# A change to a kernel

A Trainium2 kernel in Tile for eight cores. Each change is traced through the code before it is run; then its result is given, and at the end why.

## The inputs

From the reference program:

~~~python
kernel_name = 'mk_conv_preact_d2_conv_nhwc256_836ebb'
~~~

The reference program's inputs, by name, type and shape, before any split over the cores:

~~~text
x: bfloat16 [1, 128, 256, 256]
L0_conv_nonbatched_bias: bfloat16 [1, 8, 256, 256]
L0_conv_Wq: bfloat16 [256, 256]
L0_conv_Wk: bfloat16 [256, 256]
L0_conv_Wv: bfloat16 [256, 256]
L0_conv_Wg: bfloat16 [256, 256]
L0_conv_gating_bias: bfloat16 [256]
L0_conv_Wo: bfloat16 [256, 256]
L0_conv_bo: bfloat16 [256]
L1_conv_mask: bfloat16 [1, 128, 256]
L1_conv_nonbatched_bias: bfloat16 [1, 8, 256, 256]
L1_conv_w_qkv: bfloat16 [768, 256]
L1_conv_w_gate: bfloat16 [256, 256]
L1_conv_gating_bias: bfloat16 [256]
L1_conv_w_o: bfloat16 [256, 256]
L1_conv_b_o: bfloat16 [256]
~~~

## The kernel

This version passes the check below. Parts that the changes do not touch are left out, as marked.

~~~python
import numpy as np
import concourse.libnrt as ln
from concourse import mybir
from concourse.kernels.custom_comms.operand import get_peer_info
BF = mybir.dt.bfloat16
F32 = mybir.dt.float32
AF = mybir.ActivationFunctionType
OP = mybir.AluOpType
AX = mybir.AxisListType
GROUPS = [list(range(8))]
SCALE = 32.0 ** -0.5
NROW = 16
NPAIR = 8
NU = 4 * NPAIR
REC_MAX = 2.0**8
REC_MIN = 2.0**-60
BIAS_SQ_MAX = 1600.0
LOGICAL = {a.logical: a for a in (ln.ArmIdentity(k, n=128) for k in range(128))}
def input_shard_spec():
    return {
        "x": (None, ("core_a", "core_b", "hbm"), None, None),
        "L1_conv_mask": (None, ("core_a", "core_b", "hbm"), None),
    }
def col(ap_1d, tile_, nc, eng):
    eng.dma_start(out=tile_, in_=ap_1d.rearrange("(k p) -> p k", p=128))
def kernel(tc, ins, outs):
# ... lines 27 to 33 left out
    ident = cp.tile([128, 128], BF, name="ident")
    grp = cp.tile([128, 128], F32, name="grp")
    ones_bf = cp.tile([128, 1], BF, name="ones_bf")
# ... lines 37 to 40 left out
    ones_r = cp.tile([1, 128], BF, name="ones_r")
    nc.gpsimd.memset(ones_r[:], 1.0)
    ones_f = cp.tile([128, 128], F32, name="ones_f")
    nc.gpsimd.memset(ones_f[:], 1.0)
    x1T = cp.tile([128, 2, NROW * 256], BF, name="x1T")
    expB1 = cp.tile([128, 8, 2, 256], BF, name="expB1")
    W1 = cp.tile([128, 5, 2, 256], BF, name="W1")
    em = cp.tile([128, 2, NROW], F32, name="em")
    bo_b = cp.tile([128, 256], BF, name="bo_b")
    vecs = cp.tile([128, 3, 2], BF, name="vecs")
    gbh = cp.tile([128, 2, 2], F32, name="gbh")
    rec0 = cp.tile([128, NROW * 2, 2, 4], F32, name="rec0")
    rec1 = cp.tile([128, NROW * 2, 2, 4], F32, name="rec1")
    st1 = cp.tile([128, 2, 2, NPAIR + 1], F32, name="st1")
    bmax = cp.tile([128, 4], F32, name="bmax")
    nrm = cp.tile([128, 2, 4], F32, name="nrm")
    l0_cm = tc.sbuf_pool(name="l0", bufs=1)
    lp = l0_cm.__enter__()
    xT = lp.tile([128, 2, NROW * 256], BF, name="xT")
    expB0 = lp.tile([128, 8, 2, 256], BF, name="expB0")
    W0 = lp.tile([128, 5, 2, 256], BF, name="W0")
    st_cm = tc.sbuf_pool(name="st", bufs=1)
    sp = st_cm.__enter__()
    x_nat = sp.tile([128, NROW, 2, 256], BF, name="x_nat")
    wn = sp.tile([128, 2, 5, 2, 256], BF, name="wn")
    bn = sp.tile([128, 2, 8, 2, 256], BF, name="bn")
    mk = sp.tile([NROW, 256], BF, name="mk")
    mke = sp.tile([NROW, 256], BF, name="mke")
    sst = sp.tile([128, 4], F32, name="sst")
    scr = sp.tile([128, 128], F32, name="scr")
# ... lines 71 to 83 left out
    def load_w(l, js=range(5)):
        return [nc.sync.dma_start(out=wn[:, l, j], in_=wsrc[l][j].rearrange("(b p) c -> p b c", p=128)) for j in js]
    def load_b(l, hs=((0, 4), (4, 8))):
        return [
            nc.sync.dma_start(out=bn[:, l, a:b], in_=bsrc[l][0, a:b].rearrange("h (p t) k -> p h t k", t=2)) for a, b in hs
        ]
    load_w(0, (0, 1))
    load_b(0, ((0, 4), (4, 6)))
    bo0 = cp.tile([128, 2], F32, name="bo0")
    psS_cm = tc.psum_pool(name="psS", bufs=2)
    psS = psS_cm.__enter__()
# ... lines 95 to 100 left out
    zero = sp.tile([128, 512], BF, name="zero")
    nc.vector.memset(zero[:], 0.0)
    def warm_pe(n=1):
        warm = psV.tile([128, 512], F32, name="pv")
        for w in range(n):
            nc.tensor.matmul(warm[:], zero[:, 0:128], zero[:], start=True, stop=True)
    warm_pe(8)
    gram2 = psS.tile([128, 2, 2, 256], F32, name="S")
    sums2 = psS.tile([128, 2, 2, 256], F32, name="S")
    gram = [gram2[:, b].rearrange("p a b -> p (a b)") for b in range(2)]
    sums = [sums2[:, b].rearrange("p a b -> p (a b)") for b in range(2)]
    def ppt():
        return psP.tile([128, 512], F32, name="pp")
    def evac(eng, dst, src, scale=None):
        if eng == 0:
            nc.vector.tensor_copy(dst, src) if scale is None else nc.vector.tensor_scalar(dst, src, scale, None, OP.mult)
        else:
            nc.scalar.activation(dst, src, AF.Copy, scale=1.0 if scale is None else scale)
    def x_transposes(p, eng, bank=None):
        tv = (ppt()[:] if bank is None else bank).bitcast(BF).rearrange("p (b c) -> p b c", b=2)
        for b in range(2):
            for i in range(4):
                nc.tensor.transpose(tv[:, b, i * 128 : i * 128 + 128], x_nat[:, 2 * p + i // 2, i % 2, b * 128 : b * 128 + 128], ident[:])
        fin = lambda: evac(eng, xT[:, :, p * 512 : p * 512 + 512], tv)
        return fin() if bank is None else fin
    def prep_w(l, W, j, eng):
        n = min(2, 5 - j)
        tv = ppt()[:].bitcast(BF).rearrange("p (j k e) -> p j k e", j=2, k=2)
        for jj in range(n):
            for k in range(2):
                for b in range(2):
                    nc.tensor.transpose(tv[:, jj, k, b * 128 : b * 128 + 128], wn[:, l, j + jj, b, k * 128 : k * 128 + 128], ident[:])
        evac(eng, W[:, j : j + n], tv[:, 0:n], scale=0.5 if j == 4 else None)
    def prep_b(l, E, h, bank=None):
        tv = (ppt()[:] if bank is None else bank).bitcast(BF).rearrange("p (h k q) -> p h k q", h=2, k=2)
        for hh in range(2):
            for kt in range(2):
                for qt in range(2):
                    nc.tensor.transpose(tv[:, hh, kt, qt * 128 : qt * 128 + 128], bn[:, l, h + hh, qt, kt::2], ident[:])
        fin = lambda: nc.scalar.activation(E[:, h : h + 2], tv, AF.Exp)
        return fin() if bank is None else fin
    bsq = {}
    marks = {}
    def bias_sq(l, hb, after):
        b2 = sp.tile([128, 1024], BF, name=f"b2_{l}{hb}")
        v = bn[:, l, 2 * hb : 2 * hb + 2].rearrange("p h t k -> p (h t k)")
        sq = nc.gpsimd.tensor_tensor(b2[:], v, v, OP.mult)
        if after is not None:
            tc.add_manual_dep(
                sq.ins, after.ins.name, mybir.DependencyInfo(mybir.DependencyClass.Sync, mybir.DependencyReason.DATA), reason="fill the gap"
            )
        bsq[(l, hb)] = b2
    def bias_sq_end(part):
        pt = ppt()
        hbs = (0, 1, 2, 3) if part == 0 else (0, 1, 3)
        for n, hb in enumerate(hbs):
            for c in range(8):
                nc.tensor.matmul(
                    pt[:, n * 8 + c : n * 8 + c + 1], bsq[(part, hb)][:, c * 128 : c * 128 + 128], ones_bf[:], start=True, stop=True
                )
        return lambda: nc.vector.tensor_reduce(bmax[:, part : part + 1], pt[:, 0 : 8 * len(hbs)], AX.X, OP.max)
    def bias_sq_act(l, hb):
        junk = sp.tile([128, 1024], BF, name="b2_act")
        v = bn[:, l, 2 * hb : 2 * hb + 2].rearrange("p h t k -> p (h t k)")
        nc.scalar.activation(junk[:], v, AF.Square, scale=40.0 / 70.0, accum_out=bmax[:, hb : hb + 1])
# ... lines 166 to 173 left out
    late = load_w(0, (2, 3)) + load_b(0, ((6, 8),)) + load_w(0, (4,))
# ... lines 175 to 177 left out
    late.append(nc.sync.dma_start(out=bo_b[:], in_=ins["L1_conv_b_o"][:].unsqueeze(0).to_broadcast([128, 256])))
    late.append(nc.sync.dma_start(out=mk[:], in_=ins["L1_conv_mask"][0]))
    late += load_w(1) + load_b(1)
    for d in late:
        tc.add_manual_dep(
            d.ins, pay_last.ins.name, mybir.DependencyInfo(mybir.DependencyClass.Sync, mybir.DependencyReason.DATA), reason="load order"
        )
    def gather(l, payload):
        allst = cp.tile([128, 8, 4], F32, name=f"allst{l}")
        with tc.collective(replica_groups=GROUPS, shared_outs=[allst[:]], sems=1) as cc:
            cc.remote_dma_broadcast_einops(allst[:], payload, remote_sem=cc.sems[0], repeat="R p f -> S p R f")
            cc.wait_inc(cc.sems[0], 16, acquire=[allst[:]])
        return allst
    def stats(l, allst):
        tot = wk.tile([128, 4], F32, name="tot")
        nc.vector.tensor_reduce(tot[:], allst[:].rearrange("p r f -> p f r"), AX.X, OP.add)
        pt = ppt()
        nc.tensor.matmul(pt[:, 0:4], grp[:], tot[:], start=True, stop=True)
        mv = cp.tile([128, 2], F32, name=f"mv{l}")
        nc.vector.tensor_copy(mv[:], pt[:, 0:2])
        mvs[l] = mv
        var = wk.tile([128, 2], F32, name="var")
        nc.vector.scalar_tensor_tensor(var[:], mv[:], -1.0, mv[:], OP.mult, OP.mult)
        nc.vector.scalar_tensor_tensor(var[:], pt[:, 2:4], 1e-5, var[:], OP.add, OP.add)
        marks["pow"] = nc.gpsimd.tensor_tensor(nrm[:, l, 0:2], var[:], half[:], OP.pow)
    mvs = {}
    half = cp.tile([128, 2], F32, name="half")
    nc.gpsimd.memset(half[:], -0.5)
    allst0 = gather(0, sst[:])
    prep_w(0, W0, 0, 1)
    x_transposes(0, 0)
    spare = [psS.tile([128, 2, 2, 256], F32, name="S")[:].rearrange("p a b c -> p a (b c)") for _ in range(2)]
# ... lines 210 to 216 left out
    evs = [prep_b(0, expB0, 4, spare[1][:, 0]), x_transposes(2, 1, psV.tile([128, 512], F32, name="pv")[:])]
    for f in evs:
        f()
    def vec_prep():
        nc.vector.tensor_scalar(gbh[:, 0], vecs[:, 0], 0.5, None, OP.mult)
        nc.vector.tensor_scalar(gbh[:, 1], vecs[:, 2], 0.5, None, OP.mult)
        nc.vector.tensor_copy(bo0[:], vecs[:, 1])
    def mask_exp():
        m1 = sp.tile([NROW, 256], F32, name="m1")
        nc.vector.tensor_scalar(m1[:], mk[:], -1.0, 1e9, OP.add, OP.mult)
        nc.scalar.activation(mke[:], m1[:], AF.Exp)
    def mask_prep():
        t = ppt()[:].bitcast(BF)
        for kt in range(2):
            nc.tensor.transpose(t[:, kt * 16 : kt * 16 + 16], mke[:, kt::2], ident[0:16, 0:16])
        return lambda: nc.vector.tensor_copy(em[:].rearrange("p k r -> p (k r)"), t[:, 0:32])
    def make_layer(l, src, W, E, rec, finish_pair, extra, tail):
        st = {}
        def get(p):
            return st.setdefault(p, {})
        def xn(p):
            d = get(p)
            d["xn"] = wk.tile([128, 2, 512], BF, name="xn")
            if p == 0:
                for c in (slice(0, 512),):
                    for k in range(2):
                        nc.vector.tensor_scalar(
                            d["xn"][:, k, c], src[:, k, c], mvs[l][:, k : k + 1], nrm[:, l, k : k + 1], OP.subtract, OP.mult
                        )
                nc.vector.scalar_tensor_tensor(nrm[:, l, 2:4], mvs[l][:], -1.0, nrm[:, l, 0:2], OP.mult, OP.mult)
                return
            for k in range(2):
                eng = nc.vector if l == 1 and k == 1 else nc.gpsimd
                marks["xn"] = eng.tensor_scalar(
                    d["xn"][:, k], src[:, k, 512 * p : 512 * p + 512], nrm[:, l, k : k + 1], nrm[:, l, 2 + k : 3 + k], OP.mult, OP.add
                )
        def proj_T(p, j, name, b, c0=0, n=512, eng=0):
            d = get(p)
            if name not in d:
                d[name] = wk.tile([128, 2, 512], BF, name=name)
            t = ppt()
            for k in range(2):
                nc.tensor.matmul(
                    t[:, 0:n], W[:, j, k, b * 128 : b * 128 + 128], d["xn"][:, k, c0 : c0 + n], start=(k == 0), stop=(k == 1)
                )
            dst = d[name][:, b, c0 : c0 + n]
            if j == 3:
                nc.scalar.activation(dst, t[:, 0:n], AF.Tanh, bias=gbh[:, l, b : b + 1], scale=0.5)
            else:
                evac(eng, dst, t[:, 0:n])
        def proj_V(p, half):
            d = get(p)
            if half == 0:
                d["v"] = wk.tile([128, 4, 8, 33], BF, name="v")
                if l == 0:
                    nc.gpsimd.memset(d["v"][:, :, :, 32:33], 1.0)
                else:
                    for r in range(2):
                        nc.vector.tensor_copy(
                            d["v"][:, 2 * r : 2 * r + 2, :, 32], em[:, :, 2 * p + r].unsqueeze(2).to_broadcast([128, 2, 8])
                        )
            t = ppt()
            for tt in range(2):
                for k in range(2):
                    c0 = half * 256 + tt * 128
                    nc.tensor.matmul(t[:, tt * 256 : tt * 256 + 256], d["xn"][:, k, c0 : c0 + 128], W[:, 2, k], start=(k == 0), stop=(k == 1))
            if l == 0:
                evac(
                    1 if half == 0 and p else 0,
                    d["v"][:, 2 * half : 2 * half + 2, :, 0:32],
                    t[:].rearrange("p (t h c) -> p t h c", t=2, h=8),
                )
            else:
                for tt in range(2):
                    dst = d["v"][:, 2 * half + tt, :, 0:32]
                    tv = t[:, tt * 256 : tt * 256 + 256].rearrange("p (h c) -> p h c", h=8)
                    e = em[:, tt, 2 * p + half : 2 * p + half + 1]
                    if half == 0 and p:
                        nc.scalar.activation(dst, tv, AF.Copy, scale=e)
                    else:
                        nc.vector.tensor_scalar(dst, tv, e, None, OP.mult)
        def qk(s):
            p, i = divmod(s, 4)
            row, hg = divmod(i, 2)
            d = get(p)
            S = [psS.tile([128, 2, 2, 256], F32, name="S") for _ in range(2)]
            for kt in range(2):
                for h4 in range(4):
                    a = 32 * h4
                    nc.tensor.matmul(
                        S[h4 // 2][:, h4 % 2, kt],
                        d["k"][a : a + 32, hg, row * 256 + kt * 128 : row * 256 + kt * 128 + 128],
                        d["q"][a : a + 32, hg, row * 256 : row * 256 + 256],
                        start=True,
                        stop=True,
                        tile_position=(a, 0),
                    )
            for half in range(2):
                P = wk.tile([128, 2, 2, 256], BF, name="P", bufs=4)
                nc.scalar.activation(P[:], S[half][:], AF.Exp, scale=SCALE)
                d[("P", i, half)] = P
        def mult_split(s):
            p, i = divmod(s, 4)
            d = get(p)
            P = d.pop(("P", i, 0))
            PB = wk.tile([128, 2, 2, 256], BF, name="PB", bufs=7)
            h0 = (i % 2) * 4
            for h, eng in enumerate((nc.gpsimd, nc.vector)):
                m = eng.tensor_tensor(
                    PB[:, h].rearrange("p b c -> p (b c)"),
                    P[:, h].rearrange("p b c -> p (b c)"),
# ... lines 328 to 333 left out
        def mult(s, half):
            p, i = divmod(s, 4)
            hg = i % 2
            d = get(p)
            P = d.pop(("P", i, half))
            PB = wk.tile([128, 2, 2, 256], BF, name="PB", bufs=7)
            h0 = hg * 4 + half * 2
            eng = nc.gpsimd if half == 0 and 1 <= s else nc.vector
            marks["mult"] = eng.tensor_tensor(
                PB[:].rearrange("p a b c -> p (a b c)"),
                P[:].rearrange("p a b c -> p (a b c)"),
                E[:, h0 : h0 + 2].rearrange("p a b c -> p (a b c)"),
                OP.mult,
            )
            if eng is nc.gpsimd:
                marks["pool_mult"] = marks["mult"]
            d[("PB", i, half)] = PB
        def pv(s, between=None):
            p, i = divmod(s, 4)
            row, hg = divmod(i, 2)
            d = get(p)
            d["pv"] = psV.tile([128, 512], F32, name="pv")[:, 0:264].rearrange("p (t h c) -> p t h c", t=2, h=4)
            for h4 in range(4):
                PB = d[("PB", i, h4 // 2)]
                for qt in range(2):
                    for kt in range(2):
                        nc.tensor.matmul(
                            d["pv"][:, qt, h4],
                            PB[:, h4 % 2, kt, qt * 128 : qt * 128 + 128],
                            d["v"][:, 2 * row + kt, hg * 4 + h4],
                            start=(kt == 0),
                            stop=(kt == 1),
                        )
            rc = rec[:, (2 * p + row) * 2 + hg]
            nc.vector.reciprocal(rc, d["pv"][:, :, :, 32])
            if between:
                between()
            if hg == 0:
                d["w"] = wk.tile([128, 2, 256], BF, name="w")
            nc.vector.tensor_tensor(
                d["w"][:, :, hg * 128 : hg * 128 + 128].rearrange("p t (h c) -> p t h c", h=4),
                d["pv"][:, :, :, 0:32],
                rc.unsqueeze(3).to_broadcast([128, 2, 4, 32]),
                OP.mult,
            )
            if hg == 1:
                d[("w", row)] = d["w"]
        def g1(p):
            d = get(p)
            d["g1"] = wk.tile([128, 2, 512], BF, name="g1")
            nc.vector.tensor_scalar(d["g1"][:], d["g"][:], 1.0, None, OP.add)
        def gate(p, row):
            d = get(p)
            w = d.pop(("w", row))
            wT = ppt()[:].bitcast(BF)[:, 0:512].rearrange("p (b q) -> p b q", b=2)
            for b in range(2):
                for qt in range(2):
                    nc.tensor.transpose(wT[:, b, qt * 128 : qt * 128 + 128], w[:, qt, b * 128 : b * 128 + 128], ident[:])
            if row == 0:
                d["gT"] = wk.tile([128, 2, 512], BF, name="gT")
            nc.vector.tensor_tensor(
                d["gT"][:, :, row * 256 : row * 256 + 256], wT, d["g1"][:, :, row * 256 : row * 256 + 256], OP.mult
            )
        fill = {}
        def build():
            def at(s, f):
                fill.setdefault(s, []).append(f)
            for p in range(NPAIR):
                b = 4 * p
                last = p == NPAIR - 1
                at(b - 3 if p else -1, lambda p=p: xn(p))
                if p == 0:
                    for n, name in enumerate(("q", "k")):
                        for blk, c0, when in ((0, 0, -1), (1, 0, 0), (0, 256, 1), (1, 256, 2)):
                            eng = 0
                            at(when, lambda n=n, name=name, blk=blk, c0=c0, eng=eng: proj_T(0, n, name, blk, c0, 256, eng))
                else:
                    at(b - 2, lambda p=p: proj_T(p, 0, "q", 0))
                    at(b - 2, lambda p=p: proj_T(p, 1, "k", 0, eng=1 if p == 1 else l))
                    at(b - 1, lambda p=p: proj_T(p, 0, "q", 1))
                    at(b - 1, lambda p=p: proj_T(p, 1, "k", 1, eng=int(p == 1 and l == 0)))
                at(b if p else 1, lambda p=p: proj_V(p, 0))
                at(b + 1 if p else 2, lambda p=p: proj_V(p, 1))
                at(b + 1 if p else 2, lambda p=p: proj_T(p, 3, "g", 0))
                at(b + (2 if last else 3), lambda p=p: proj_T(p, 3, "g", 1))
                if not (last and l == 1):
                    at(b + (3 if last else 4), lambda p=p: g1(p))
            for p in range(NPAIR):
                b = 4 * p
                last = p == NPAIR - 1
                fin = finish_pair(p, get)
                if not last:
                    at(b + 4, lambda p=p: gate(p, 0))
                    at(b + 6, lambda p=p: gate(p, 1))
                for k, f in fin:
                    at(k, f)
            for k, f in extra:
                at(k, f)
        def run(lo=-9, hi=999):
            if not fill:
                build()
            for s in range(max(lo, int(min(fill))), min(hi, NU - 1)):
                if s >= 0:
                    qk(s)
                late = 3 <= s <= NU - 4
                if s >= 1 and not late:
                    mult(s - 1, 1)
                for f in fill.get(s - 0.25, []) + fill.get(s, []):
                    f()
                if s >= 0:
                    mult(s, 0)
                for f in fill.get(s + 0.5, []):
                    f()
                if s >= 2:
                    pv(s - 2, (lambda: mult(s - 1, 1)) if late else None)
            if hi < NU:
                return
            assert max(fill) <= NU + 2
            tail(qk, mult, mult_split, pv, gate, g1, get, fill)
        return run
    def fin0(p, get):
        def piece(b, c0, n, idx):
            d = get(p)
            t = ppt()
            for k in range(2):
                nc.tensor.matmul(
                    t[:, 0:n], W0[:, 4, k, b * 128 : b * 128 + 128], d["gT"][:, k, c0 : c0 + n], start=(k == 0), stop=(k == 1)
                )
            dst = slice(512 * p + c0, 512 * p + c0 + n)
            nc.vector.scalar_tensor_tensor(
                x1T[:, b, dst], t[:, 0:n], bo0[:, b : b + 1], xT[:, b, dst], OP.add, OP.add, accum_out=st1[:, 0, b, idx : idx + 1]
            )
        def square(b, c0, n, idx, eng=1):
            sq = lp.tile([128, 512], BF, name=f"sq{eng}")
            src = x1T[:, b, 512 * p + c0 : 512 * p + c0 + n]
            acc = st1[:, 1, b, idx : idx + 1]
            if eng:
                nc.scalar.activation(sq[:, 0:n], src, AF.Square, accum_out=acc)
            else:
                nc.vector.scalar_tensor_tensor(sq[:, 0:n], src, 1.0, src, OP.mult, OP.mult, accum_out=acc)
        b0 = 4 * p
        if p < NPAIR - 1:
            late = p == NPAIR - 2
            return [
                (b0 + (7 if late else 8), lambda: piece(0, 0, 512, p)),
                (b0 + (8 if late else 9), lambda: piece(1, 0, 512, p)),
                (b0 + (8 if late else 10), lambda: square(0, 0, 512, p)),
                (b0 + (9 if late else 12), lambda: square(1, 0, 512, p)),
            ]
        res = []
        for row in range(2):
            for b in range(2):
                res.append((NU + 1 + row, lambda b=b, row=row: piece(b, 256 * row, 256, p + row)))
            if row == 1:
                res.append((NU + 2, lambda: bias_sq_act(1, 2)))
            for b in range(2):
                res.append((NU + 1 + row, lambda b=b, row=row: square(b, 256 * row, 256, p + row, eng=0 if row and b else 1)))
        return res
    extra0 = [
        (0, lambda: prep_w(0, W0, 2, 0)),
        (0, lambda: prep_b(0, expB0, 6)),
        (0, vec_prep),
        (2, lambda: prep_w(0, W0, 4, 1)),
    ]
    extra0 += [(k, lambda i=i: x_transposes(3 + i, 0)) for i, k in enumerate((5, 9, 13, 17, 21))]
    def tail0(qk, mult, mult_split, pv, gate, g1, get, fill):
        last = NU - 1
        def go(k):
            for f in fill.get(k, []):
                f()
        qk(last)
        mult(last - 1, 1)
        pv(last - 2)
        go(last)
        mult_split(last)
        pv(last - 1)
        prep_w(1, W1, 0, 1)
        fill_s = psS.tile([128, 2, 2, 256], F32, name="S")[:, 0].rearrange("p a b -> p (a b)")
        def keep(n):
            for _ in range(n):
                nc.tensor.matmul(fill_s, W0[:, 4, 0, 0:128], W0[:, 0:2, 0], start=True, stop=True)
        keep(3)
        mult(last, 1)
        gate(NPAIR - 1, 0)
        go(last + 1)
        pv(last)
        go(last + 2)
        keep(3)
        gate(NPAIR - 1, 1)
        go(last + 3)
    make_layer(0, xT, W0, expB0, rec0, fin0, extra0, tail0)()
    for l, hb in ((0, 2), (0, 3), (1, 0)):
        bias_sq(l, hb, marks["pool_mult"])
    pay1 = wk.tile([128, 4], F32, name="pay1")
    nc.vector.tensor_reduce(pay1[:], st1[:].rearrange("p a b c -> p (a b) c"), AX.X, OP.add)
    allst1 = gather(1, pay1[:])
    prep_w(1, W1, 2, 0)
    prep_b(1, expB1, 0)
    prep_w(1, W1, 4, 1)
    mask_exp()
    warm_pe(4)
    stats(1, allst1)
    for hb in (1, 3):
        bias_sq(1, hb, marks["pow"])
    spare = psS.tile([128, 2, 2, 256], F32, name="S")[:].rearrange("p a b c -> p a (b c)")
    prep_b(1, expB1, 2)
    evs = [prep_b(1, expB1, 4, spare[:, 0]), prep_b(1, expB1, 6, spare[:, 1])]
    for f in evs:
        f()
    late1 = [
        (-1, lambda: warm_pe(2)),
        (-1, lambda: mask_prep()()),
        (0, lambda: bias_sq_end(0)()),
        (1, lambda: warm_pe(1)),
        (3, lambda: bias_sq_end(1)()),
    ]
    oks = cp.tile([128, 3], F32, name="oks")
    def check(n, rec, a, b):
        rf = rec[:, a:b].rearrange("p a b c -> p (a b c)")
        okc = wk.tile([128, 256], F32, name="okc", bufs=1)
        oc = okc[:, 0 : (b - a) * 8]
        nc.vector.tensor_scalar(oc, rf, REC_MAX, None, OP.is_le)
        nc.vector.scalar_tensor_tensor(oc, rf, REC_MIN, oc, OP.is_ge, OP.mult, accum_out=oks[:, n : n + 1])
    def early_checks():
        check(1, rec1, 0, 24)
        bok = wk.tile([128, 2], F32, name="bok")
        nc.vector.tensor_reduce(bok[:, 0:1], bmax[:, 0:3], AX.X, OP.max)
        nc.vector.tensor_scalar(bok[:, 1:2], bok[:, 0:1], BIAS_SQ_MAX, None, OP.is_le)
        nc.vector.tensor_tensor(oks[:, 0:1], oks[:, 0:1], bok[:, 1:2], OP.mult)
    late1 += [(4, lambda: check(0, rec0, 0, 32)), (26, early_checks)]
    sender = []
    send_flag = []
    tail_o = []
    flag_in = cp.tile([128, 1], F32, name="flag_in")
    flag_all = cp.tile([128, 8, 1], F32, name="flag_all")
    ov = out[0, :, :, :].rearrange("(g r) (p t) c -> p g r t c", r=NROW, t=2)
    chunks = [(2 * i, 0, 2) for i in range(NPAIR - 3)] + [(NROW - 6 + i, 0, 1) for i in range(2)]
    chunks += [(NROW - 4 + r, t, 0) for r in range(4) for t in range(2)]
    FREE = 8
    def fin_piece(p, get, r):
        d = get(p)
        if r == 0:
            d["o"] = wk.tile([128, 1024], BF, name="o", bufs=2)
        t = ppt()
        for tt in range(2):
            c0 = r * 256 + tt * 128
            dst = t[:, tt * 256 : tt * 256 + 256]
            for k in range(2):
                nc.tensor.matmul(dst, d["gT"][:, k, c0 : c0 + 128], W1[:, 4, k], start=(k == 0), stop=False, skip_group_check=True)
            for k in range(2):
                nc.tensor.matmul(
                    dst[:, k * 128 : k * 128 + 128],
                    x1T[:, k, 512 * p + c0 : 512 * p + c0 + 128],
                    ident[:],
                    start=False,
                    stop=(k == 1),
                    skip_group_check=True,
                )
        nc.vector.tensor_tensor(
            d["o"][:, r * 512 : r * 512 + 512].rearrange("p (t c) -> p t c", t=2),
            t[:].rearrange("p (t c) -> p t c", t=2),
            bo_b[:].unsqueeze(1).to_broadcast([128, 2, 256]),
            OP.add,
        )
    def fin1(p, get):
        def piece(r):
            fin_piece(p, get, r)
        b0 = 4 * p
        if p < NPAIR - 3:
            return [
                (b0 + 5, lambda: piece(0)),
                (b0 + 8, lambda: piece(1)),
                (b0 + 9.5, lambda: sender[0](p, get(p)["o"][:])),
            ]
        if p == NPAIR - 1:
            return []
        if p == NPAIR - 3:
            return [
                (b0 + 5, lambda: piece(0)),
                (b0 + 6.5, lambda: sender[0](p, get(p)["o"][:, 0:512])),
                (b0 + 6.75, lambda: piece(1)),
                (b0 + 8, lambda: sender[0](p + 1, get(p)["o"][:, 512:1024])),
            ]
        return [
            (b0 + 5, lambda: piece(0)),
            (b0 + 6, lambda: sender[0](p + 1, get(p)["o"][:, 0:256])),
            (b0 + 6, lambda: sender[0](p + 2, get(p)["o"][:, 256:512])),
        ]
    def out_pre(p, r, t):
        nc.tensor.matmul(
            t.rearrange("p (t c) -> p t c", t=2),
            ones_r[:],
            bo_b[0:1, :].unsqueeze(1).to_broadcast([1, 2, 256]),
            start=True,
            stop=False,
            skip_group_check=True,
        )
        for tt in range(2):
            c0 = 512 * p + r * 256 + tt * 128
            for k in range(2):
                dst = t[:, tt * 256 + k * 128 : tt * 256 + k * 128 + 128]
                nc.tensor.matmul(dst, x1T[:, k, c0 : c0 + 128], ident[:], start=False, stop=False, skip_group_check=True)
    def out_row(d, r, t, o, engs, ci):
        for tt in range(2):
            c0 = r * 256 + tt * 128
            dst = t[:, tt * 256 : tt * 256 + 256]
            for k in range(2):
                nc.tensor.matmul(dst, d["gT"][:, k, c0 : c0 + 128], W1[:, 4, k], start=False, stop=(k == 1), skip_group_check=True)
        for tt in range(2):
            half = slice(256 * tt, 256 * tt + 256)
            evac(engs[tt], o[:, half], t[:, half])
            sender[0](ci + tt, o[:, half])
    def warm_pp(n):
        warm = ppt()
        for w in range(n):
            nc.tensor.matmul(warm[:], W1[:, 4, 0, 0:128], W1[:, 0:2, 0], start=True, stop=True)
    def tail1(qk, mult, mult_split, pv, gate, g1, get, fill):
        last = NU - 1
        p6, p7 = NPAIR - 2, NPAIR - 1
        nch = len(chunks)
        d6, d7 = get(p6), get(p7)
        o14, o15 = [wk.tile([128, 512], BF, name=f"o{r}", bufs=1) for r in (14, 15)]
        tail_o.extend((d6["o"], o14, o15))
        warm_pp(1)
        qk(last)
        mult(last - 1, 1)
        fin_piece(p6, get, 1)
        for t in range(2):
            sender[0](nch - 6 + t, d6["o"][:, 512 + 256 * t : 768 + 256 * t])
        pv(last - 2)
        g1(p7)
        t14 = ppt()[:]
        out_pre(p7, 0, t14)
        mult_split(last)
        gate(p7, 0)
        pv(last - 1)
        t15 = psS.tile([128, 2, 2, 256], F32, name="S")[:, 0].rearrange("p a b -> p (a b)")
        out_pre(p7, 1, t15)
        mult(last, 1)
        out_row(d7, 0, t14, o14, (1, 1), nch - 4)
        pv(last)
        check(2, rec1, 24, 32)
        gate(p7, 1)
        okp = ppt()
        nc.tensor.matmul(okp[:, 0:3], ones_f[:], oks[:], start=True, stop=True)
        oksum = wk.tile([128, 1], F32, name="oksum")
        nc.vector.tensor_reduce(oksum[:], okp[:, 0:3], AX.X, OP.add)
        nc.vector.tensor_scalar(flag_in[:], oksum[:], 128.0 * 512, None, OP.not_equal)
        send_flag[0]()
        out_row(d7, 1, t15, o15, (1, 0), nch - 2)
    layer1 = make_layer(1, x1T, W1, expB1, rec1, fin1, late1, tail1)
    layer1(hi=4)
    ms_cm.__exit__(None, None, None)
    st_cm.__exit__(None, None, None)
    l0_cm.__exit__(None, None, None)
    rv_cm = tc.sbuf_pool(name="rv", bufs=1)
    rv = rv_cm.__enter__()
    recv = [rv.tile([128, 7, n * 512 or 256], BF, name=f"recv{i}") for i, (r0, t0, n) in enumerate(chunks)]
    with tc.collective(
        replica_groups=GROUPS, shared_outs=[t[:] for t in recv] + [flag_all[:]], sems=len(chunks) + 2
    ) as cc:
        def send(i, o):
            r0, t0, n = chunks[i]
            for arm in tc.SwitchCoreId([mybir.EngineType.Pool, mybir.EngineType.SP], n=128):
                r = arm.logical % 8
                base = arm.logical - r
                if r != 0:
                    peer = get_peer_info(arm.pa, LOGICAL[base].pa)
                    cc.remote_dma(
                        recv[i][:, r - 1, :],
                        o,
                        remote_sem=cc.sems[i],
                        pid=peer.peer_pid,
                        routing_id=peer.peer_routing_id,
                        dma_engine_mask=peer.peer_dma_mask,
                        local_sem=cc.sems[len(chunks) + 1] if i >= len(chunks) - FREE else None,
                    )
                    if i == len(chunks) - 1:
                        cc.wait_inc(
                            cc.sems[len(chunks) + 1],
                            FREE * bin(peer.peer_dma_mask).count("1"),
                            acquire_for_writing=[t[:] for t in tail_o],
                            block_collective=True,
                        )
                else:
                    tot = 0
                    for rr in range(1, 8):
                        tot += bin(get_peer_info(LOGICAL[base + rr].pa, arm.pa).peer_dma_mask).count("1")
                    own = ov[:, 0, r0, t0] if n == 0 else ov[:, 0, r0 : r0 + n].rearrange("p r t c -> p r (t c)")
                    nc.sync.dma_start(out=own, in_=o if n == 0 else o.rearrange("p (r f) -> p r f", r=n))
                    cc.wait_inc(cc.sems[i], tot, acquire=[recv[i][:]])
                    if n == 0:
                        nc.sync.dma_start(out=ov[:, 1:8, r0, t0], in_=recv[i][:])
                    for rr in range(n):
                        nc.sync.dma_start(
# ... lines 729 to 734 left out
        ms_cm.__enter__()
        sender.append(send)
        send_flag.append(
            lambda: cc.remote_dma_broadcast_einops(
                flag_all[:], flag_in[:], remote_sem=cc.sems[len(chunks)], repeat="R p f -> S p R f"
# ... lines 740 to 744 left out
    flag_i = cp.tile([1, 1], mybir.dt.int32, name="flag_i")
    nc.vector.tensor_reduce(flag_i[:], flag_all[0:1].rearrange("p r f -> p (r f)"), AX.X, OP.max)
    rv_cm.__exit__(None, None, None)
    for c in (psV_cm, psP_cm, psS_cm, work_cm):
        c.__exit__(None, None, None)
    flag = nc.values_load(flag_i[0:1, 0:1], min_val=0, max_val=1)
    with tc.If(flag != 0):
        safe_path(tc, ins, out[0], dict(ident=ident, grp=grp, ones_bf=ones_bf, bo_b=bo_b, gbh=gbh, nrm=nrm, half=half, wsrc=wsrc, bsrc=bsrc))
    const.__exit__(None, None, None)
def local_stats(nc, x_nat, gram, sums, c, scr, sst):
    for t in range(2 * NROW):
        for b in range(2):
            blk = x_nat[:, t // 2, t % 2, b * 128 : b * 128 + 128]
            nc.tensor.matmul(gram[b][:, 0:128], blk, blk, start=(t == 0), stop=(t == 2 * NROW - 1))
            nc.tensor.matmul(sums[b][:, 0:1], blk, c["ones_bf"][:], start=(t == 0), stop=(t == 2 * NROW - 1))
    for b in range(2):
        nc.vector.tensor_copy(sst[:, b : b + 1], sums[b][:, 0:1])
        nc.vector.scalar_tensor_tensor(
            scr[:], gram[b][:, 0:128], 1.0, c["ident"][:], OP.mult, OP.mult, accum_out=sst[:, 2 + b : 3 + b]
        )
def safe_path(tc, ins, ov, c):
    nc = tc.nc
    ident = c["ident"]
    x = ins["x"]
    with tc.sbuf_pool(name="s_res", bufs=1) as rs:
        xs = rs.tile([128, NROW, 2, 256], BF, name="xs")
        wt = rs.tile([128, 5, 2, 256], BF, name="wt")
        bias = rs.tile([128, 8, 2, 256], BF, name="bias")
        bob = rs.tile([128, 2, 256], BF, name="bob")
        for r in range(NROW):
            nc.sync.dma_start(out=xs[:, r], in_=x[0, r].rearrange("(t p) c -> p t c", p=128))
        for l in range(2):
            if l == 1:
                with tc.psum_pool(name="s_st", bufs=1) as pst:
                    gram = [pst.tile([128, 512], F32, name=f"sg{b}") for b in range(2)]
                    sums = [pst.tile([128, 512], F32, name=f"ss{b}") for b in range(2)]
                    sst = rs.tile([128, 4], F32, name="s_sst")
                    scr = rs.tile([128, 128], F32, name="s_scr")
                    local_stats(nc, xs, gram, sums, c, scr, sst)
                    allst = rs.tile([128, 8, 4], F32, name="s_all")
# ... lines 785 to 787 left out
                    tot = rs.tile([128, 4], F32, name="s_tot")
                    nc.vector.tensor_reduce(tot[:], allst[:].rearrange("p r f -> p f r"), AX.X, OP.add)
                    pt = pst.tile([128, 512], F32, name="s_pt")
                    nc.tensor.matmul(pt[:, 0:4], c["grp"][:], tot[:], start=True, stop=True)
                    mv = rs.tile([128, 2], F32, name="s_mv")
                    nc.vector.tensor_copy(mv[:], pt[:, 0:2])
                    var = rs.tile([128, 2], F32, name="s_var")
                    nc.vector.scalar_tensor_tensor(var[:], mv[:], -1.0, mv[:], OP.mult, OP.mult)
                    nc.vector.scalar_tensor_tensor(var[:], pt[:, 2:4], 1e-5, var[:], OP.add, OP.add)
                    nc.gpsimd.tensor_tensor(c["nrm"][:, 1, 0:2], var[:], c["half"][:], OP.pow)
                    nc.vector.scalar_tensor_tensor(c["nrm"][:, 1, 2:4], mv[:], -1.0, c["nrm"][:, 1, 0:2], OP.mult, OP.mult)
            with tc.sbuf_pool(name=f"s_wk{l}", bufs=2) as sw:
                safe_layer(tc, ins, c, l, rs, sw, xs, wt, bias, bob)
        with tc.sbuf_pool(name="s_rv", bufs=1) as rv:
            recv = rv.tile([128, 7, NROW * 512], BF, name="s_recv")
            tiny = rs.tile([128, 2], F32, name="s_tiny")
            tinyall = rs.tile([128, 8, 2], F32, name="s_tinyall")
# ... lines 805 to 835 left out
def safe_layer(tc, ins, c, l, rs, sw, xs, wt, bias, bob):
    nc = tc.nc
    ident = c["ident"]
    nrm = c["nrm"]
    with tc.psum_pool(name=f"s_ps{l}", bufs=2) as ps, tc.psum_pool(name=f"s_pt{l}", bufs=2) as pst:
        def mm():
            return ps.tile([128, 512], F32, name="s_mm")
        def tr():
            return pst.tile([128, 1024], BF, name="s_tr")
        for j in range(5):
            wn = sw.tile([128, 2, 256], BF, name="s_wn")
            nc.sync.dma_start(out=wn[:], in_=c["wsrc"][l][j].rearrange("(b p) c -> p b c", p=128))
            t = tr()
            for k in range(2):
                for b in range(2):
                    nc.tensor.transpose(t[:, k * 256 + b * 128 : k * 256 + b * 128 + 128], wn[:, b, k * 128 : k * 128 + 128], ident[:])
            nc.vector.tensor_scalar(
                wt[:, j], t[:, 0:512].rearrange("p (k e) -> p k e", k=2), 0.5 if j == 4 else 1.0, None, OP.mult
            )
        nc.sync.dma_start(out=bias[:], in_=c["bsrc"][l][0].rearrange("h (t p) k -> p h t k", p=128))
        bo_src = ins["L0_conv_bo"] if l == 0 else ins["L1_conv_b_o"]
        nc.sync.dma_start(out=bob[:], in_=bo_src[:].unsqueeze(0).unsqueeze(0).to_broadcast([128, 2, 256]))
        for r in range(NROW):
            t = tr()
            for b in range(2):
                for tt in range(2):
                    nc.tensor.transpose(t[:, b * 256 + tt * 128 : b * 256 + tt * 128 + 128], xs[:, r, tt, b * 128 : b * 128 + 128], ident[:])
            xn = sw.tile([128, 2, 256], BF, name="s_xn")
            for b in range(2):
                nc.vector.tensor_scalar(
                    xn[:, b], t[:, b * 256 : b * 256 + 256], nrm[:, l, b : b + 1], nrm[:, l, 2 + b : 3 + b], OP.mult, OP.add
                )
            qkg = []
            for j in (0, 1, 3):
                p = mm()
                for b in range(2):
                    for k in range(2):
                        nc.tensor.matmul(p[:, b * 256 : b * 256 + 256], wt[:, j, k, b * 128 : b * 128 + 128], xn[:, k], start=(k == 0), stop=(k == 1))
                o = sw.tile([128, 2, 256], BF, name=f"s_q{j}")
                for b in range(2):
                    if j == 3:
                        nc.scalar.activation(o[:, b], p[:, b * 256 : b * 256 + 256], AF.Tanh, bias=c["gbh"][:, l, b : b + 1], scale=0.5)
                    else:
                        nc.vector.tensor_copy(o[:, b], p[:, b * 256 : b * 256 + 256])
                qkg.append(o)
            q, k_, g = qkg
            p = mm()
            for tt in range(2):
                for k in range(2):
                    nc.tensor.matmul(p[:, tt * 256 : tt * 256 + 256], xn[:, k, tt * 128 : tt * 128 + 128], wt[:, 2, k], start=(k == 0), stop=(k == 1))
            v = sw.tile([128, 2, 256], BF, name="s_v")
            nc.vector.tensor_copy(v[:], p[:].rearrange("p (t e) -> p t e", t=2))
            if l == 1:
                mk = sw.tile([128, 256], BF, name="s_mk")
                nc.sync.dma_start(out=mk[:], in_=ins["L1_conv_mask"][0, r].unsqueeze(0).to_broadcast([128, 256]))
                mb = sw.tile([128, 256], F32, name="s_mb")
                nc.vector.tensor_scalar(mb[:], mk[:], -1.0, 1e9, OP.add, OP.mult)
            for h in range(8):
                hb, ho = divmod(h, 4)
                a = 32 * ho
                lg = mm()
                lf = sw.tile([128, 2, 256], F32, name="s_lf")
                pr = sw.tile([128, 2, 256], BF, name="s_pr")
                mx = sw.tile([128, 2], F32, name="s_mx")
                sm = sw.tile([128, 2], F32, name="s_sm")
                for qt in range(2):
                    dst = lg[:, qt * 256 : qt * 256 + 256]
                    nc.tensor.matmul(
                        dst, q[a : a + 32, hb, qt * 128 : qt * 128 + 128], k_[a : a + 32, hb], start=True, stop=True, tile_position=(a, 0)
                    )
                    if l == 1:
                        nc.vector.scalar_tensor_tensor(lf[:, qt], dst, SCALE, mb[:], OP.mult, OP.add)
                        nc.vector.tensor_tensor(lf[:, qt], lf[:, qt], bias[:, h, qt], OP.add)
                    else:
                        nc.vector.scalar_tensor_tensor(lf[:, qt], dst, SCALE, bias[:, h, qt], OP.mult, OP.add)
                nc.vector.tensor_reduce(mx[:], lf[:], AX.X, OP.max, negate=True)
                for qt in range(2):
                    nc.scalar.activation(lf[:, qt], lf[:, qt], AF.Exp, bias=mx[:, qt : qt + 1], accum_out=sm[:, qt : qt + 1])
                nc.vector.reciprocal(sm[:], sm[:])
                for qt in range(2):
                    nc.vector.tensor_scalar(pr[:, qt], lf[:, qt], sm[:, qt : qt + 1], None, OP.mult)
                t = tr()
                for kt in range(2):
                    for qt in range(2):
                        nc.tensor.transpose(t[:, kt * 256 + qt * 128 : kt * 256 + qt * 128 + 128], pr[:, qt, kt * 128 : kt * 128 + 128], ident[:])
                pT = sw.tile([128, 2, 256], BF, name="s_pT")
                nc.vector.tensor_copy(pT[:], t[:, 0:512].rearrange("p (k q) -> p k q", k=2))
                w = mm()
                for qt in range(2):
                    for kt in range(2):
                        nc.tensor.matmul(w[:, qt * 32 : qt * 32 + 32], pT[:, kt, qt * 128 : qt * 128 + 128], v[:, kt, h * 32 : h * 32 + 32], start=(kt == 0), stop=(kt == 1))
                if h == 0:
                    wn_ = sw.tile([128, 2, 256], BF, name="s_w")
# ... lines 929 to 933 left out
            gT = sw.tile([128, 2, 256], BF, name="s_gT")
# ... lines 935 to 941 left out
            tmp = sw.tile([128, 2, 256], F32, name="s_tmp")
# ... lines 943 to 945 left out
~~~

## The check

Each version is built for the chip and then run in the instruction-level simulator with its race detector on. The run must end, and the outputs must be finite and agree with the reference within bounds. A version can fail by a data race, a semaphore race, a deadlock, NaN or inf, wrong values, a read of memory that it has not written, or a refusal by the build. The simulator fills memory that was never written with NaN and refuses most reads of bytes that still belong to an earlier tile. Tile gives a tile its slot at its first write; tiles of one tag take their slots in the order in which the code first writes them, while other ready work may be reordered; a deadlock over slots is found when the kernel is built.

## Change 1, to the kernel above

~~~diff
--- before.py
+++ after.py
@@ -472,23 +472,62 @@
             else:
                 nc.vector.scalar_tensor_tensor(sq[:, 0:n], src, 1.0, src, OP.mult, OP.mult, accum_out=acc)
         b0 = 4 * p
-        if p < NPAIR - 1:
-            late = p == NPAIR - 2
-            return [
-                (b0 + (7 if late else 8), lambda: piece(0, 0, 512, p)),
-                (b0 + (8 if late else 9), lambda: piece(1, 0, 512, p)),
-                (b0 + (8 if late else 10), lambda: square(0, 0, 512, p)),
-                (b0 + (9 if late else 12), lambda: square(1, 0, 512, p)),
-            ]
-        res = []
-        for row in range(2):
+        if p == NPAIR - 1:
+            return []
+        if p == NPAIR - 2:
+            return [(b0 + 7, lambda: piece(0, 0, 512, p))]
+        return [
+            (b0 + 8, lambda: piece(0, 0, 512, p)),
+            (b0 + 9, lambda: piece(1, 0, 512, p)),
+            (b0 + 10, lambda: square(0, 0, 512, p)),
+            (b0 + 12, lambda: square(1, 0, 512, p)),
+        ]
+    def square0(p, b):
+        sq = lp.tile([128, 512], BF, name="sq1")
+        nc.scalar.activation(
+            sq[:], x1T[:, b, 512 * p : 512 * p + 512], AF.Square, accum_out=st1[:, 1, b, p : p + 1]
+        )
+    def last_row(row, t, d):
+        c0 = 512 * (NPAIR - 1) + 256 * row
+        idx = NPAIR - 1 + row
+        def pre():
             for b in range(2):
-                res.append((NU + 1 + row, lambda b=b, row=row: piece(b, 256 * row, 256, p + row)))
-            if row == 1:
-                res.append((NU + 2, lambda: bias_sq_act(1, 2)))
+                nc.tensor.matmul(
+                    t[:, b * 256 : b * 256 + 256], ident[:], xT[:, b, c0 : c0 + 256], start=True, stop=False, skip_group_check=True
+                )
+        def mm():
             for b in range(2):
-                res.append((NU + 1 + row, lambda b=b, row=row: square(b, 256 * row, 256, p + row, eng=0 if row and b else 1)))
-        return res
+                for k in range(2):
+                    nc.tensor.matmul(
+                        t[:, b * 256 : b * 256 + 256],
+                        W0[:, 4, k, b * 128 : b * 128 + 128],
+                        d["gT"][:, k, 256 * row : 256 * row + 256],
+                        start=False,
+                        stop=(k == 1),
+                        skip_group_check=True,
+                    )
+        def squares():
+            for b in range(2):
+                sq = lp.tile([128, 512], BF, name="sq1")
+                nc.scalar.activation(
+                    sq[:, 0:256],
+                    t[:, b * 256 : b * 256 + 256],
+                    AF.Square,
+                    bias=bo0[:, b : b + 1],
+                    accum_out=st1[:, 1, b, idx : idx + 1],
+                )
+        def evacs():
+            for b in range(2):
+                nc.vector.scalar_tensor_tensor(
+                    x1T[:, b, c0 : c0 + 256],
+                    t[:, b * 256 : b * 256 + 256],
+                    bo0[:, b : b + 1],
+                    zero[:, 0:256],
+                    OP.add,
+                    OP.add,
+                    accum_out=st1[:, 0, b, idx : idx + 1],
+                )
+        return pre, mm, squares, evacs
     extra0 = [
         (0, lambda: prep_w(0, W0, 2, 0)),
         (0, lambda: prep_b(0, expB0, 6)),
@@ -512,15 +551,36 @@
         def keep(n):
             for _ in range(n):
                 nc.tensor.matmul(fill_s, W0[:, 4, 0, 0:128], W0[:, 0:2, 0], start=True, stop=True)
-        keep(3)
+        p6, d6, d7 = NPAIR - 2, get(NPAIR - 2), get(NPAIR - 1)
+        t0 = ppt()[:]
+        pre0, mm0, sq0, ev0 = last_row(0, t0, d7)
+        pre0()
+        keep(2)
         mult(last, 1)
         gate(NPAIR - 1, 0)
-        go(last + 1)
+        t6 = ppt()
+        for k in range(2):
+            nc.tensor.matmul(t6[:], W0[:, 4, k, 128:256], d6["gT"][:, k, :], start=(k == 0), stop=(k == 1))
+        square0(p6, 0)
         pv(last)
-        go(last + 2)
+        mm0()
+        sq0()
+        dst = slice(512 * p6, 512 * p6 + 512)
+        nc.vector.scalar_tensor_tensor(
+            x1T[:, 1, dst], t6[:], bo0[:, 1:2], xT[:, 1, dst], OP.add, OP.add, accum_out=st1[:, 0, 1, p6 : p6 + 1]
+        )
+        square0(p6, 1)
+        t1 = psS.tile([128, 2, 2, 256], F32, name="S")[:, 0].rearrange("p a b -> p (a b)")
+        pre1, mm1, sq1, ev1 = last_row(1, t1, d7)
+        pre1()
+        keep(2)
+        gate(NPAIR - 1, 1)
+        ev0()
+        keep(2)
+        mm1()
         keep(3)
-        gate(NPAIR - 1, 1)
-        go(last + 3)
+        sq1()
+        ev1()
     make_layer(0, xT, W0, expB0, rec0, fin0, extra0, tail0)()
     for l, hb in ((0, 2), (0, 3), (1, 0)):
         bias_sq(l, hb, marks["pool_mult"])
@@ -555,12 +615,12 @@
         nc.vector.tensor_scalar(oc, rf, REC_MAX, None, OP.is_le)
         nc.vector.scalar_tensor_tensor(oc, rf, REC_MIN, oc, OP.is_ge, OP.mult, accum_out=oks[:, n : n + 1])
     def early_checks():
-        check(1, rec1, 0, 24)
+        check(1, rec1, 0, 16)
         bok = wk.tile([128, 2], F32, name="bok")
         nc.vector.tensor_reduce(bok[:, 0:1], bmax[:, 0:3], AX.X, OP.max)
         nc.vector.tensor_scalar(bok[:, 1:2], bok[:, 0:1], BIAS_SQ_MAX, None, OP.is_le)
         nc.vector.tensor_tensor(oks[:, 0:1], oks[:, 0:1], bok[:, 1:2], OP.mult)
-    late1 += [(4, lambda: check(0, rec0, 0, 32)), (26, early_checks)]
+    late1 += [(4, lambda: check(0, rec0, 0, 32)), (19, early_checks), (2, lambda: bias_sq_act(1, 2))]
     sender = []
     send_flag = []
     tail_o = []
@@ -672,7 +732,7 @@
         mult(last, 1)
         out_row(d7, 0, t14, o14, (1, 1), nch - 4)
         pv(last)
-        check(2, rec1, 24, 32)
+        check(2, rec1, 16, 32)
         gate(p7, 1)
         okp = ppt()
         nc.tensor.matmul(okp[:, 0:3], ones_f[:], oks[:], start=True, stop=True)
~~~

### Trace

1. The hunks, in the diff's order.
   - `fin0`: pair 7 returns `[]`, and pair 6 keeps only `piece(0, 0, 512, p)` at 31. Pairs 0 to 5 keep four entries at b0+8, +9, +10 and +12.
   - New `square0` writes tag `sq1` in `lp` and st1[:,1,b,p].
   - New `last_row` has `pre`, `mm`, `squares` and `evacs`. It uses one PSUM bank `t`, `ident`, `xT`, `W0`, gT, `bo0`, `zero`, `x1T`, and st1 columns 7 and 8.
   - `tail0`: `go(last + 1)`, `go(last + 2)` and `go(last + 3)` go. t0 and t6 come from `ppt`, t1 from tag `S`, and the `keep` counts change.
   - `early_checks` covers rec1 0:16 and moves to s=19. `bias_sq_act(1, 2)` moves to layer 1, s=2.
   - `check(2, rec1, 16, 32)` replaces 24:32.

2. Is rec1 written before the earlier check? `pv(s)` writes `rec[:, (2 * p + row) * 2 + hg]`, which is index s. Fills at s=19 come before that trip's `pv(17)`, so indices 0 to 16 are already emitted, and 0:16 is covered. `check(2, ...)` follows `pv(last)`, so 16 to 31 are written. The counts are 256, 128 and 128, which sum to 512 and match `128.0 * 512`. `okc` holds 256 columns and at most 256 are used. This closes.

3. Does `bias_sq_act(1, 2)` still have its buffers? `layer1(hi=4)` runs s=-1 to 3, so the s=2 fill is emitted before `st_cm.__exit__`. It reads bn[:,1,4:6] and writes bmax[:,2:3]. `early_checks` reads `bmax[:, 0:3]` at s=19, after columns 0 and 1 were filled at s=0 and s=3. The scratch `b2_act` existed before, so nothing grows. This closes.

4. Are the new operands legal and written? `zero` is memset in `sp` and stays open during layer 0. `bo0` comes from `vec_prep` at s=0. `squares` is ScalarE reading fp32 PSUM, and `evacs` is VectorE with one PSUM tensor input and an SBUF `zero`, which is within the one-PSUM-input limit. The matmuls of `last_row` write 256 fp32 columns inside a 512-column bank. No illegal operand appears.

5. Does `tail0` still run every scheduled layer 0 fill? With NU=32, the `run` loop covers `range(..., min(hi, NU - 1))`, so s goes up to 30. The tail then runs only `go(last)`, which is key 31.
   - p=0, b0=0: keys 8, 9, 10, 12, all inside the loop.
   - p=4, b0=16: keys 24, 25, 26, 28, inside.
   - p=5, b0=20: keys 28, 29, 30 and 32.
   - p=6: key 31, run by `go(last)`. p=7 has no finishing entry, and its g1 is at 31.

   Key 32 is `(b0 + 12, lambda: square(1, 0, 512, p))` for pair 5. In the earlier text `go(last + 1)` ran it.

6. Does the new tail replace that call? `square0(p6, 0)` and `square0(p6, 1)` have p6=6, and `last_row` writes columns 7 and 8. None writes st1[:,1,1,5]. `assert max(fill) <= NU + 2` holds with 32 and does not notice an unrun key. So the sum of squares for pair 5, b=1 is never produced.

7. Who reads that cell? `nc.vector.tensor_reduce(pay1[:], st1[:].rearrange("p a b c -> p (a b) c"), AX.X, OP.add)` covers all nine columns of every (a, b), and the group a=1, b=1 includes column 5. st1 has NPAIR+1 = 9 columns, and the earlier code wrote each through 0 to 6, 7 and 8. No printed line clears st1. Some setup lines are left out, but nothing shown relies on a memset. The read therefore meets bytes that the kernel never wrote, which hold NaN. `gather(1, pay1[:])` would carry the value to every core and on into nrm.

8. Does `last_row` accumulate correctly? In `pre`, b=0 writes t[:,0:256] with `start=True`, then b=1 writes t[:,256:512] with `start=True`. Both are in one 2 KiB bank and all four quadrants. The Trainium skill's PSUM page states that a first matmul clears the written bits over the entire bank for the quadrants it writes, leaving data. After b=1 the bits of columns 0:256 are clear. Then `mm` for b=0, k=0 has `start=False` and overwrites, so the residual xT is lost for b=0 in both of the last rows. The b=1 half still has its bits set and adds. By contrast `out_pre` starts once over all 512 columns. This is a second, finite-value fault: x1T and the statistics for channel half 0 of rows 14 and 15 are wrong.

9. Could the PSUM slots lock? `fill_s` and t1 are the two `S` tiles after qk(31), and both can be live together. On `ppt`, t0 is held from `pre0` to `ev0`, while the gate tiles and t6 come and go. Each short tile has its own evacuation that does not need t0, so one other free slot would serve them. The pool's count is in a left-out line, and nothing printed shows a cycle.

10. Are `squares` and `evacs` ordered on the same bank? ScalarE reads and VectorE reads share t0 and t1. Tile's tracking serialises two engines on one bank, so no collision follows. The reuse of `sq1` is a write after write on ScalarE, with tracked dependencies. This closes.

11. Weighing: two faults hold on every schedule. The dropped key 32 makes `pay1` read the unwritten st1[:,1,1,5], and this is met inside layer 1's statistics, well before outputs are compared. The lost residual only shows in final values. The forecast is a read of never-written memory at that reduce, which would appear as NaN on the way if the simulator reports only the value; wrong values rank behind both.

Verdict before the run: it reads memory that it has not written, or goes out of bounds (chance of passing: 3 in 100).

### Result

The version read memory that it had not written, or went out of bounds.

~~~text
concourse.bass_interp.WorkerFailure: Worker process crashed during simulation: 1 (exit code 1), 2 (exit code 1), 3 (exit code 1), 4 (exit code 1), 5 (exit code 1), 6 (exit code 1), 7 (exit code 1), 8 (exit code 1)
Worker 1 raised RuntimeError: Attempt to read data for sbuf tensor st1_119 (id: 20) accessed memory that's partially uninitialized
(The other workers' errors are in this exception's `raised`, and on stderr.)
~~~

## Trying a fix

Steps 5 to 7 found it: tensor st1, partially uninitialized on worker 1 as on all eight, misses st1[:,1,1,5], fill key 32. Restoring go(last + 1) supplies it. Step 8's second start=True is mended too, by one matmul over all 512 columns.

~~~diff
--- before.py
+++ after.py
@@ -492,8 +492,12 @@
         idx = NPAIR - 1 + row
         def pre():
-            for b in range(2):
-                nc.tensor.matmul(
-                    t[:, b * 256 : b * 256 + 256], ident[:], xT[:, b, c0 : c0 + 256], start=True, stop=False, skip_group_check=True
-                )
+            nc.tensor.matmul(
+                t.rearrange("p (b c) -> p b c", b=2),
+                ident[:],
+                xT[:, :, c0 : c0 + 256],
+                start=True,
+                stop=False,
+                skip_group_check=True,
+            )
         def mm():
             for b in range(2):
@@ -559,4 +563,5 @@
         mult(last, 1)
         gate(NPAIR - 1, 0)
+        go(last + 1)
         t6 = ppt()
         for k in range(2):
~~~

Key 32 now holds only pair 5's second square, so the reduce finds all 36 cells of st1 written. The single start covers both halves before any accumulation, so each keeps its residual. The square takes no PSUM tile and reuses tag sq1; the matmul has the operand shapes of out_pre. The remaining risk is another fault hidden behind this stop, in the layer 1 tail or the left-out lines, and it weighs little. Chance of passing: 89 in 100.

The patched version passed the check.

The run confirms the two hunks together, in the simulator and not on a chip. It proves neither alone, and the start hunk answers no message. The patch cures the fault and gives up no part of the change. `assert max(fill) <= NU + 2` still admits unrun keys 33 and 34. "on worker 1 as on all eight" overstates: the error text is worker 1's, the others show exit codes. "the operand shapes of out_pre" is false: those operands have 1 partition, these 128.

## Why change 1 failed

The deciding rule is the check's own: memory must be written before it is read. Before the change, `go(last + 1)` in `tail0` ran the entry of pair 5 that falls past the loop and past `go(last)`.

A chip would be harmed too: by the code, stale SBUF bytes would enter `pay1`, be broadcast by `gather(1, ...)`, and falsify layer 1's variance on every core (not run).

The trace in hindsight. The forecast was right; steps 5 to 7 decided it. Step 5's "p=7 has no finishing entry, and its g1 is at 31" stands: b0 = 28, plus 3. Step 7's nine columns also recount. Step 7 leans on left-out setup lines for the absence of a clear; the message settles that doubt. Step 9 leaves the `ppt` slot count open. The result does not give the count, but the version reached the simulator, and a deadlock over slots is found when the kernel is built, so there was none.

Step 8's second fault is sound by the Trainium skill's PSUM page: the second `start=True` in one bank leaves columns 0:256 to be overwritten. The failing run stopped before the outputs were compared, so it was not observed. The patched version lacks it: `pre` issues one matmul over all 512 columns.

To carry over. When a tail stops running some keys of a schedule, compute the late keys of every entry, the extra ones included, and check that the loop or a remaining call runs each one. A dropped entry leaves undone whatever it writes, here an accumulator column.
